# A change to a kernel

A Trainium2 kernel in Tile for eight cores. Each change is traced through the code before it is run; then its result is given, and at the end why.

## The inputs

From the reference program:

~~~python
kernel_name = 'mk_audio_tower_d1_tok_aud1d512_400009'
~~~

The reference program's inputs, by name, type and shape, before any split over the cores:

~~~text
x: bfloat16 [32, 160000]
L0_attn_W_Q: bfloat16 [8, 512, 64]
L0_attn_W_K: bfloat16 [8, 512, 64]
L0_attn_W_V: bfloat16 [8, 512, 64]
L0_attn_W_G: bfloat16 [512, 512]
L0_attn_W_O: bfloat16 [512, 512]
L0_attn_gn_weight: bfloat16 [512]
L0_attn_gn_bias: bfloat16 [512]
L0_ffn_W: bfloat16 [256, 512]
L0_ffn_B_param: bfloat16 [256, 512]
L0_ffn_attn_cos: bfloat16 [256, 512]
L0_ffn_attn_sin: bfloat16 [256, 512]
L0_ffn_proj_cos_w: bfloat16 [512, 256]
L0_ffn_proj_sin_w: bfloat16 [512, 256]
~~~

## The kernel

This version passes the check below.

~~~python
import math
from contextlib import ExitStack
import numpy as np
import ml_dtypes
from concourse import mybir
import concourse.bass as bass
BF = mybir.dt.bfloat16
F32 = mybir.dt.float32
I32 = mybir.dt.int32
I16 = mybir.dt.int16
ACT = mybir.ActivationFunctionType
ALU = mybir.AluOpType
AX = mybir.AxisListType.X
NB, S, D, H, DH, NN = 4, 313, 512, 8, 64, 256
P = 105
SP = 315
TP = 106
FC = np.array([0.0, 0.1532, 0.2637, 0.3713, 0.4763, 0.5776, 0.6745, 0.7654, 0.8473, 0.9168, 0.9685, 0.9965])
FS = np.array([0.1111, 0.2217, 0.3315, 0.4394, 0.5444, 0.646, 0.7424, 0.8305, 0.9064, 0.9641, 0.9959])
NE, NO = len(FC), len(FS)
NK = NE + NO
NJ = 16
XMAX = math.sqrt(511.0)
TURN = 65536.0
def input_shard_spec():
    r = ("core_a", "core_b", "hbm")
    return {
        "x": (r, None),
        "L0_ffn_W": (None, r),
        "L0_ffn_B_param": (None, r),
        "L0_ffn_attn_cos": (None, r),
        "L0_ffn_attn_sin": (None, r),
    }
def _interp():
    xs = XMAX * np.cos(np.linspace(0, np.pi / 2, 700))
    w = np.sin(np.linspace(0, np.pi / 2, 500))
    pts, mats = [], []
    for f, nodes, off in ((np.cos, FC, 0.0), (np.sin, FS, 0.5)):
        target = f(np.outer(xs, w))
        lw = np.linalg.lstsq(f(np.outer(xs, nodes)), target, rcond=None)[0]
        xj = (np.arange(NJ) + off) / (NJ - 0.5) * XMAX * 1.5
        b = f(np.outer(xj, w))
        c = np.linalg.solve(b @ b.T + (7e-5) ** 2 * len(w) * np.eye(NJ), b @ lw.T)
        pts.append(xj)
        mats.append(c)
    return pts, mats
def _consts():
    k = np.arange(D)[:, None].astype(np.float64)
    t = np.arange(D)[None, :].astype(np.float64)
    dct = np.cos(np.pi * (2.0 * t + 1.0) * k / (2.0 * D)) * np.sqrt(2.0 / D)
    dct[0] = np.sqrt(1.0 / D)
    sv = (np.arange(0, DH, 2) + 0.4 * DH) / (1.4 * DH)
    pos = np.arange(SP).astype(np.float64)
    scale = sv[None, :] ** (pos / 512.0)[:, None]
    inv = 1.0 / 10000.0 ** (np.arange(DH // 2) / (DH // 2))
    ang = pos[:, None] * inv[None, :]
    tabs = []
    for sc in (scale, 1.0 / scale):
        for fn in (np.cos, np.sin):
            tabs.append(np.tile((fn(ang) * sc).T, (4, 1)))
    xpos = np.stack(tabs, axis=1)
    gam = 1.0 - np.exp(np.linspace(math.log(1.0 / 32), math.log(1.0 / 512), H))
    dist = np.abs(np.arange(5 * P)[None, :] - 2 * P - np.arange(P)[:, None])
    dm = gam[None, :, None] ** dist[:, None]
    pts, mats = _interp()
    cm = np.zeros((32, NK))
    cm[:NJ, :NE] = mats[0]
    cm[NJ:, NE:] = mats[1]
    sc = np.concatenate(pts) / (2 * np.pi)
    ph = np.concatenate([np.full(NJ, 0.25), np.zeros(NJ)])
    fconst = np.concatenate([np.tile(cm, (4, 1)), np.tile(sc, 4)[:, None], np.tile(ph, 4)[:, None], 6.283185 * np.tile(ph, 4)[:, None], np.eye(128)], axis=1)
    bf = lambda a: np.ascontiguousarray(a).astype(ml_dtypes.bfloat16)
    return dict(
        dct=bf(dct.T),
        xpos=bf(xpos),
        dm=bf(dm),
        ident=bf(np.eye(128)),
        fconst=np.ascontiguousarray(fconst).astype(np.float32),
    )
def kernel(tc, ins, outs):
    nc = tc.nc
    V, A, G, T = nc.vector, nc.scalar, nc.gpsimd, nc.tensor
    out = outs[0]
    groups = [list(range(8))]
    cst = {k: nc.inline_tensor(v, name=k) for k, v in _consts().items()}
    MF = NK * 2 * 128
    wall = nc.dram_tensor("wall", [2, 8, 64, MF], BF)
    wdr = nc.dram_tensor("wdr", [128, 128], F32)
    gath = [[nc.dram_tensor("gath%d_%d" % (b, t), [P, 8, D], BF) for t in range(3)] for b in range(NB - 1)]
    left, right = ExitStack(), ExitStack()
    def pool(name, bufs, side="left"):
        return (left if side == "left" else right).enter_context(tc.sbuf_pool(name=name, bufs=bufs, side=side, reuse_waits="tile"))
    with left:
        keep, k2, small = pool("keep", 1), pool("k2", 2), pool("small", 4)
        wa, a2, a1, b2, b1 = pool("wa", 1, "right"), pool("a2", 2, "right"), pool("a1", 1, "right"), pool("b2", 2, "right"), pool("b1", 1, "right")
        psc = left.enter_context(tc.psum_pool(name="psc", bufs=2, reuse_waits="tile"))
        pg = left.enter_context(tc.psum_pool(name="pg", bufs=2, reuse_waits="tile"))
        pacc = left.enter_context(tc.psum_pool(name="pacc", bufs=4, reuse_waits="tile"))
        prep_stack = ExitStack()
        prep = prep_stack.enter_context(tc.sbuf_pool(name="prep", bufs=4))
        prep1 = prep_stack.enter_context(tc.sbuf_pool(name="prep1", bufs=1))
        early = [True]
        turn = {"g": 0, "sc": 0}
        def bank(shape, dt, name, kind="g"):
            own = pg if kind == "g" else psc
            turn[kind] += 1
            if early[0] and turn[kind] % 4 >= 2:
                return pacc.tile(shape, dt, name=name + "_e", tag="acc")
            return own.tile(shape, dt, name=name, tag=kind)
        def load_x(b):
            xn_ = a2.tile([P, 3, D], BF, name="xnat")
            G.memset(xn_[:, 2], 0.0)
            nc.sync.dma_start(out=xn_[:, 0:2], in_=ins["x"][b, 0:2 * P * D].rearrange("(t p d) -> p t d", p=P, d=D))
            nc.sync.dma_start(out=xn_[0:102, 2], in_=ins["x"][b, 2 * P * D:312 * D].rearrange("(p d) -> p d", d=D))
            nc.sync.dma_start(out=xn_[102:103, 2, 0:256], in_=ins["x"][b:b + 1, 312 * D:160000])
            return xn_
        def load_heads(nm):
            raw = prep.tile([128, H, 4, DH], BF, name="wraw", tag="wr", bufs=3)
            nc.sync.dma_start(out=raw[:].rearrange("p h a e -> p h (a e)"), in_=ins[nm][:, :, :].rearrange("h (p a) e -> p h (a e)", a=4))
            return raw
        nat = prep1.tile([128, 4, 2, 64], BF, name="nat")
        nats = ("L0_ffn_W", "L0_ffn_B_param", "L0_ffn_attn_cos", "L0_ffn_attn_sin")
        for i in range(4):
            nc.sync.dma_start(out=nat[:, i], in_=ins[nats[i]][:, :].rearrange("(j n) d -> n j d", j=2))
        ident = keep.tile([128, 128], BF, name="ident")
        nc.scalar.dma_start(out=ident[:], in_=cst["ident"][:, :])
        x0 = load_x(0)
        dct = wa.tile([128, 4, D], BF, name="dct")
        nc.scalar.dma_start(out=dct[:], in_=cst["dct"][:, :].rearrange("(p a) k -> p a k", a=4))
        fconst = keep.tile([128, NK + 3 + 128], F32, name="fconst")
        nc.scalar.dma_start(out=fconst[:], in_=cst["fconst"][:, :])
        identf = fconst[:, NK + 3:]
        qraw = load_heads("L0_attn_W_Q")
        kraw = load_heads("L0_attn_W_K")
        xpos = wa.tile([128, 4, SP], BF, name="xpos")
        nc.sync.dma_start(out=xpos[:], in_=cst["xpos"][:, :, :])
        wg = wa.tile([128, 4, D], BF, name="wg")
        dm = wa.tile([P, H, 5 * P], BF, name="dm")
        wo = wa.tile([128, 4, D], BF, name="wo")
        gnb = keep.tile([128, 2, 4], BF, name="gnb")
        pnat = prep1.tile([128, 2, 4, NN], BF, name="pnat")
        vraw_ = []
        def late_loads():
            vraw_.append(load_heads("L0_attn_W_V"))
            nc.sync.dma_start(out=wg[:], in_=ins["L0_attn_W_G"][:, :].rearrange("(p a) k -> p a k", a=4))
            nc.sync.dma_start(out=dm[:], in_=cst["dm"][:, :, :])
            nc.sync.dma_start(out=wo[:], in_=ins["L0_attn_W_O"][:, :].rearrange("(a p) k -> p a k", p=128))
            nc.sync.dma_start(out=gnb[:, 0], in_=ins["L0_attn_gn_weight"][:].rearrange("(a p) -> p a", p=128))
            nc.sync.dma_start(out=gnb[:, 1], in_=ins["L0_attn_gn_bias"][:].rearrange("(a p) -> p a", p=128))
            nc.sync.dma_start(out=pnat[:, 0], in_=ins["L0_ffn_proj_cos_w"][:, :].rearrange("(a p) n -> p a n", p=128))
            nc.sync.dma_start(out=pnat[:, 1], in_=ins["L0_ffn_proj_sin_w"][:, :].rearrange("(a p) n -> p a n", p=128))
        wv = wa.tile([128, 4, H, DH], BF, name="wv")
        wq = wa.tile([128, 4, 2, 2, 4, 32], BF, name="wq")
        wk = wa.tile([128, 4, 2, 2, 4, 32], BF, name="wk")
        gn = keep.tile([128, 2, 4], F32, name="gn")
        pbufs = [wa.tile([P, 3, SP], BF, name="pb%d" % i) for i in range(4)]
        projT = keep.tile([128, 4, D], BF, name="projT")
        bias = keep.tile([128, 4], F32, name="bias")
        ones = keep.tile([128, 1], BF, name="ones")
        s = keep.tile([128, 4, SP], BF, name="s")
        def prepare_weights():
            for raw, dst in ((qraw, wq), (kraw, wk)):
                for a in range(4):
                    for e in range(2):
                        G.tensor_copy(dst[:, a, e], raw[:, :, a].rearrange("p (g h) (i e) -> p g h i e", g=2, e=2)[:, :, :, :, e])
            for pb in pbufs:
                G.memset(pb[:, :, S:SP], 0.0)
            V.memset(ones[:], 1.0)
            V.memset(s[:, :, S:SP], 0.0)
        def prepare_wv():
            vraw = vraw_[0]
            vr = vraw[:].rearrange("p h a e -> p (h a) e")
            vm = small.tile([128, 32], F32, name="vm")
            V.reduce_sum(vm[:], vr, axis=AX)
            V.tensor_scalar(vm[:], vm[:], 1.0 / DH, None, ALU.mult)
            for a in range(4):
                G.tensor_tensor(wv[:, a], vraw[:, :, a], vm[:].rearrange("p (h a) -> p a h", a=4)[:, a].unsqueeze(2).to_broadcast([128, H, DH]), ALU.subtract)
        ph_e, ph_s = [], []
        dep = mybir.DependencyInfo(mybir.DependencyClass.NoSync, mybir.DependencyReason.DATA)
        def after(inst, others):
            for o in others:
                tc.add_manual_dep(inst.ins, o.ins.name, dep, reason="activation table phase")
            return inst
        def new_phase():
            ph_e.append([])
            ph_s.append([])
        def in_e(inst):
            if len(ph_s) > 1:
                after(inst, ph_s[-2])
            ph_e[-1].append(inst)
        def in_s(inst):
            after(inst, ph_e[-1])
            ph_s[-1].append(inst)
        def rstd_of(var, shape):
            n = shape[1]
            ve = small.tile(shape, F32, name="ve%d" % n)
            V.tensor_scalar(ve[:], var, 1e-5, None, ALU.add)
            r = small.tile(shape, F32, name="rs%d" % n)
            V.tensor_scalar(r[:].bitcast(I32), ve[:].bitcast(I32), -0.5, 1597463007.0, ALU.mult, ALU.add)
            q = small.tile(shape, F32, name="rq%d" % n)
            for _ in range(3):
                V.tensor_tensor(q[:], r[:], r[:], ALU.mult)
                V.scalar_tensor_tensor(q[:], q[:], -0.5, ve[:], ALU.mult, ALU.mult)
                V.scalar_tensor_tensor(r[:], q[:], 1.5, r[:], ALU.add, ALU.mult)
            return r
        def transposed(dst, src):
            for j in range(2):
                ps = bank([128, 2, 3, TP], BF, name="tp")
                for a in range(2):
                    for t in range(3):
                        T.transpose(ps[:, a, t, 0:P], src[:, t].rearrange("s (p a) -> s a p", a=4)[:, 2 * j + a], ident[:P, :P])
                A.activation(dst[:, 2 * j:2 * j + 2].rearrange("p a (t q) -> p a t q", t=3), ps[:, :, :, 0:P], ACT.Copy)
                yield 0.35, 1.2 * j, 1.0
        def layernorm_stats(src, tag):
            mv = small.tile([P, 3, 2], F32, name="mv" + tag)
            for t in range(3):
                st = small.tile([P, 6], F32, name="st" + tag)
                V.bn_stats(st[:], src[:, t])
                V.bn_aggr(mv[:, t], st[:])
            r = rstd_of(mv[:, :, 1], [P, 3])
            return mv, r
        def front(b, xn_, res):
            xT = a1.tile([128, 4, SP], BF, name="xT")
            yield from transposed(xT, xn_)
            h = b2.tile([P, 3, D], F32, name="h")
            for t in range(3):
                ps = bank([128, D], F32, name="mm")
                for a in range(4):
                    T.matmul(ps[:P], lhsT=xT[:, a, t * P:(t + 1) * P], rhs=dct[:, a], start=a == 0, stop=a == 3)
                A.activation(h[:, t], ps[:P], ACT.Copy)
                if t < 2:
                    yield 1.05, 0.0, 0.9
            mv, r = layernorm_stats(h, "1")
            xln = a1.tile([P, 3, D], BF, name="xln")
            for t in range(3):
                V.tensor_scalar(xln[:, t], h[:, t], mv[:, t, 0:1], r[:, t:t + 1], ALU.subtract, ALU.mult)
            yield 1.05, 8.0, 0.9
            yield None
            xnT = a1.tile([128, 4, SP], BF, name="xnT")
            yield from transposed(xnT, xln)
            qk = []
            for wi, w in enumerate((wq, wk)):
                raw = a1.tile([128, 2, 2, SP], BF, name="qkraw")
                for e in range(2):
                    for g in range(2):
                        ps = bank([128, D], F32, name="mm")
                        for a in range(4):
                            T.matmul(ps[:, :SP], lhsT=w[:, a, e, g].rearrange("p h i -> p (h i)"), rhs=xnT[:, a], start=a == 0, stop=a == 3)
                        A.activation(raw[:, e, g], ps[:, :SP], ACT.Copy)
                        yield 0.65, 0.0, 0.7
                pc = a1.tile([128, 2, 2, SP], BF, name="pc")
                pq = a1.tile([128, 2, 2, SP], BF, name="pq")
                flat = lambda ap: ap.rearrange("p e g s -> p (e g) s")
                V.tensor_tensor(flat(pc[:]), flat(raw[:]), xpos[:, 2 * wi].unsqueeze(1).to_broadcast([128, 4, SP]), ALU.mult)
                V.tensor_tensor(flat(pq[:]), flat(raw[:]), xpos[:, 2 * wi + 1].unsqueeze(1).to_broadcast([128, 4, SP]), ALU.mult)
                dst = a2.tile([128, 2, 2, SP], BF, name="qk%d" % wi)
                E = G if wi else V
                E.tensor_tensor(dst[:, 0], pc[:, 0], pq[:, 1], ALU.subtract)
                E.tensor_tensor(dst[:, 1], pc[:, 1], pq[:, 0], ALU.add)
                qk.append(dst)
            yield None
            v = b2.tile([P, 3, H, DH], BF, name="v")
            for t in range(3):
                ps = bank([128, D], F32, name="mm")
                for a in range(4):
                    T.matmul(ps[:P], lhsT=xnT[:, a, t * P:(t + 1) * P], rhs=wv[:, a].rearrange("p h e -> p (h e)"), start=a == 0, stop=a == 3)
                A.activation(v[:, t].rearrange("p h e -> p (h e)"), ps[:P], ACT.Copy)
                yield 1.05, 0.0, 0.9
            res += [h, qk[0], qk[1], v, xnT]
        def swish(xnT, sw):
            for m in range(4):
                ps = bank([128, D], F32, name="mm")
                for a in range(4):
                    T.matmul(ps[:, :SP], lhsT=wg[:, a, m * 128:(m + 1) * 128], rhs=xnT[:, a], start=a == 0, stop=a == 3)
                th = b1.tile([128, SP], F32, name="th")
                in_e(A.activation(th[:], ps[:, :SP], ACT.Tanh, scale=0.5))
                V.scalar_tensor_tensor(sw[:, m], th[:], 1.0, ps[:, :SP], ALU.add, ALU.mult)
                yield 0.65, 0.0, 1.0
        def scores(pr, q, k, sm):
            g, hh0 = pr // 2, 2 * (pr % 2)
            nm = small.tile([P, 2, 3], F32, name="nm")
            for t in range(3):
                pss = [bank([128, D], F32, name="sc", kind="sc") for _ in range(2)]
                for e in range(2):
                    for j in range(2):
                        r0 = 32 * (hh0 + j)
                        T.matmul(pss[j][:P, :S], lhsT=q[r0:r0 + 32, e, g, t * P:(t + 1) * P], rhs=k[r0:r0 + 32, e, g, 0:S], start=e == 0, stop=e == 1)
                for j in range(2):
                    hd = 2 * pr + j
                    V.reduce_max(nm[:, j, t:t + 1], pss[j][:P, :S], axis=AX, negate=True)
                    in_e(A.activation(pbufs[hd % 4][:, t, 0:S], pss[j][:P, :S], ACT.Exp, bias=nm[:, j, t:t + 1], accum_out=sm[:, t, hd:hd + 1]))
                yield 0.8, -1.0, 0.0
        def pv(pr, v, yu):
            ptds = []
            for hd in (2 * pr, 2 * pr + 1):
                pb = pbufs[hd % 4]
                pt = bank([P, 3, 3, TP], BF, name="pt")
                for tt in range(3):
                    for t in range(3):
                        T.transpose(pt[:, 2 - tt, t, 0:P], pb[:, t, tt * P:(tt + 1) * P], ident[:P, :P])
                ptd = a2.tile([P, 3, SP], BF, name="ptd")
                d0 = dm[:, hd, 0:P]
                win = bass.AP(d0.tensor, d0.offset, [d0.ap[0], [P, 3], [P, 3], [1, P]])
                V.tensor_tensor(ptd[:].rearrange("p a (t q) -> p a t q", t=3), pt[:, :, :, 0:P], win, ALU.mult)
                ptds.append(ptd)
                yield 0.5, 1.3 * (hd % 2), 1.5
            yp = bank([128, 3, 2, DH], F32, name="yp")
            for j, hd in enumerate((2 * pr, 2 * pr + 1)):
                for t in range(3):
                    for tt in range(3):
                        T.matmul(yp[:P, t, j], lhsT=ptds[j][:, 2 - tt, t * P:(t + 1) * P], rhs=v[:, tt, hd], start=tt == 0, stop=tt == 2)
            V.tensor_copy(yu[:, :, 2 * pr:2 * pr + 2], yp[:P])
            yield 1.0, 0.0, 0.9
        def tail(h, yu, sm, sw, x2T, h2a):
            yuf = yu[:].rearrange("p t h e -> p (t h) e")
            smf = sm[:].rearrange("p t h -> p (t h)")
            ri = small.tile([P, 24], F32, name="ri")
            V.reciprocal(ri[:], smf)
            sq = b1.tile([P, 24, DH], BF, name="sq")
            V.tensor_tensor(sq[:], yuf, yuf, ALU.mult)
            va = small.tile([P, 24], F32, name="va")
            V.reduce_sum(va[:], sq[:], axis=AX)
            V.tensor_tensor(va[:], va[:], ri[:], ALU.mult)
            V.scalar_tensor_tensor(va[:], va[:], 1.0 / DH, ri[:], ALU.mult, ALU.mult)
            rg = rstd_of(va[:], [P, 24])
            V.tensor_tensor(rg[:], rg[:], ri[:], ALU.mult)
            yn = b1.tile([P, 3, D], BF, name="yn")
            G.tensor_tensor(yn[:].rearrange("p t (h e) -> p (t h) e", h=H), yuf, rg[:].unsqueeze(2).to_broadcast([P, 24, DH]), ALU.mult)
            yield 0.0, 11.0, 0.0
            zT = b1.tile([128, 4, SP], BF, name="zT")
            for j in range(2):
                ps = bank([128, 2, 3, TP], BF, name="tp")
                for a in range(2):
                    for t in range(3):
                        T.transpose(ps[:, a, t, 0:P], yn[:, t, (2 * j + a) * 128:(2 * j + a + 1) * 128], ident[:P, :P])
                    m = 2 * j + a
                    A.activation(zT[:, m].rearrange("p (t q) -> p t q", t=3), ps[:, a, :, 0:P], ACT.Identity, scale=gn[:, 0, m:m + 1], bias=gn[:, 1, m:m + 1])
                yield 0.35, 0.0, 1.6
            V.tensor_tensor(zT[:], zT[:], sw[:], ALU.mult)
            yield 0.0, 2.5, 0.0
            for t in range(3):
                ps = bank([128, D], F32, name="mm")
                for a in range(4):
                    T.matmul(ps[:P], lhsT=zT[:, a, t * P:(t + 1) * P], rhs=wo[:, a], start=a == 0, stop=a == 3)
                V.tensor_tensor(h[:, t], ps[:P], h[:, t], ALU.add)
                yield 1.05, 0.0, 1.0
            mv, r = layernorm_stats(h, "2")
            A.activation(h2a[:], h[:], ACT.Copy)
            for t in range(3):
                V.tensor_scalar(h[:, t], h[:, t], mv[:, t, 0:1], r[:, t:t + 1], ALU.subtract, ALU.mult)
            yield 0.0, 7.5, 0.0
            for a in range(4):
                ps = bank([128, D], F32, name="mm")
                for t in range(3):
                    T.transpose(ps[:, t * P:(t + 1) * P], h[:, t, a * 128:(a + 1) * 128], identf[:P, :P])
                A.activation(x2T[:, a], ps[:, :SP], ACT.Copy)
                yield 0.7, 0.0, 0.8
        def tables():
            mine = prep1.tile([128, NK, 2, 128], BF, name="mine")
            nt = nat[:].rearrange("p i j d -> p i (j d)")
            w0 = prep1.tile([128, 128], F32, name="w0")
            V.scalar_tensor_tensor(w0[:], nt[:, 0], -1.0, nt[:, 0], ALU.mult, ALU.max)
            V.tensor_scalar(w0[:], w0[:], 1.0, None, ALU.add)
            V.reciprocal(w0[:], w0[:])
            nc.sync.dma_start(out=wdr[:, :], in_=w0[:])
            trig = prep1.tile([128, 2, 128], F32, name="trig")
            for i, ph in enumerate((0.25, 0.0)):
                y = prep1.tile([128, 128], F32, name="by%d" % i)
                V.tensor_scalar(y[:], nt[:, 1], 1.0 / (2 * math.pi), ph, ALU.mult, ALU.add)
                yi = prep1.tile([128, 128], I32, name="byi%d" % i)
                V.tensor_copy(yi[:], y[:])
                V.tensor_tensor(y[:], y[:], yi[:], ALU.subtract)
                in_s(A.activation(trig[:, i], y[:], ACT.Sin, scale=6.283185))
            oms = []
            for c in range(4):
                om = prep.tile([128, 8, 128], F32, name="om")
                omf = om[:].rearrange("p c d -> p (c d)")
                src = wdr[:, :].rearrange("(g c n) d -> c g (n d)", g=4, c=4)[c]
                for g in range(4):
                    nc.sync.dma_start(out=omf[32 * g:32 * g + 32], in_=src[g:g + 1].to_broadcast([32, 1024]))
                oi = prep1.tile([128, 1024], I32, name="oi")
                V.tensor_scalar(oi[:], omf, fconst[:, NK:NK + 1], fconst[:, NK + 1:NK + 2], ALU.mult, ALU.add)
                V.scalar_tensor_tensor(omf, omf, fconst[:, NK:NK + 1], oi[:], ALU.mult, ALU.subtract)
                in_s(A.activation(omf, omf, ACT.Sin, scale=6.283185, bias=fconst[:, NK + 2:NK + 3]))
                oms.append(om)
            yield
            ab = prep1.tile([128, 4, 128], F32, name="ab")
            V.tensor_tensor(ab[:, 0], nt[:, 2], trig[:, 0], ALU.mult)
            V.tensor_tensor(ab[:, 1], nt[:, 3], trig[:, 1], ALU.mult)
            V.scalar_tensor_tensor(ab[:, 2], nt[:, 2], -1.0, trig[:, 1], ALU.mult, ALU.mult)
            V.tensor_tensor(ab[:, 3], nt[:, 3], trig[:, 0], ALU.mult)
            abT = prep1.tile([128, 4, 128], F32, name="abT")
            ps = bank([128, 4, 128], F32, name="ps_ab")
            for q in range(4):
                T.transpose(ps[:, q], ab[:, q], identf)
            V.tensor_copy(abT[:], ps[:])
            for c in range(4):
                om = oms[c]
                for g in range(4):
                    ps = bank([128, 8, NK], F32, name="ps_l")
                    for n in range(8):
                        T.matmul(ps[:, n], lhsT=om[32 * g:32 * g + 32, n], rhs=fconst[32 * g:32 * g + 32, 0:NK], start=True, stop=True)
                    n0 = 32 * g + 8 * c
                    for (k0, k1, q) in ((0, NE, 0), (NE, NK, 2)):
                        kn = k1 - k0
                        V.tensor_tensor(
                            mine[:, k0:k1, :, n0:n0 + 8],
                            ps[:, :, k0:k1].rearrange("p n k -> p k n").unsqueeze(2).to_broadcast([128, kn, 2, 8]),
                            abT[:, q:q + 2, n0:n0 + 8].unsqueeze(1).to_broadcast([128, kn, 2, 8]),
                            ALU.mult)
                if c == 1:
                    yield
            with tc.collective(replica_groups=groups, shared_outs=[wall[:, :, :, :]], sems=1) as cc:
                (recv,) = cc.sems
                inc = cc.remote_dma_broadcast_einops(wall[:, :, :, :], mine[:].rearrange("p k o n -> p (k o n)"), remote_sem=recv, repeat="R (j d) f -> S j R d f", sizes={"j": 2})
                cc.wait_inc(recv, inc, acquire=[wall[:, :, :, :]])
            V.tensor_scalar(gn[:], gnb[:], 0.5, None, ALU.mult)
            for o in range(2):
                for hf in range(2):
                    ps = bank([128, 4, 128], BF, name="ps_pr")
                    for a in range(4):
                        T.transpose(ps[:, a], pnat[:, o, a, hf * 128:(hf + 1) * 128], ident[:])
                    V.tensor_copy(projT[:, o * 2 + hf].rearrange("p (a d) -> p a d", a=4), ps[:])
        def wtile(k, src_pool):
            t = src_pool.tile([128, 2, 4, 256], BF, name="wk%d" % k if src_pool is not wf_[0] else "wk")
            nc.sync.dma_start(out=t[:].rearrange("p j g f -> p (j g) f"), in_=wall[:, :, :, k * 256:(k + 1) * 256].rearrange("j r d f -> (j r d) f").rearrange("(x p) f -> p x f", p=128))
            return t
        wf_ = []
        class Ffn:
            def __init__(self, b, x2T, h2a, tiles, wres, gdst):
                self.b, self.x2T, self.h2a, self.tiles, self.wres, self.gdst = b, x2T, h2a, tiles, wres, gdst
                self.q0 = tiles[0] * P
                q1 = min((tiles[-1] + 1) * P, SP)
                self.n, self.nr = q1 - self.q0, min(q1, S) - self.q0
                self.kf, self.units, self.ready, self.acc = 1, 0, {}, None
                self.f, self.w = {}, {}
            def outstanding(self):
                return self.kf - 1 - self.units // 4
            def feat(self, now):
                k, n, q0 = self.kf, self.n, self.q0
                wf, ff, ev = wf_
                fr, ph = (FC[k], 0.25) if k < NE else (FS[k - NE], 0.0)
                u = ff.tile([128, 4, n], I32, name="u", tag="u", bufs=2)
                V.tensor_scalar(u[:], self.x2T[:, :, q0:q0 + n], float(fr / (2 * math.pi) * TURN), ph * TURN, ALU.mult, ALU.add)
                f = ff.tile([128, 4, n], BF, name="f", tag="f")
                in_s(A.activation(f[:].rearrange("p g s -> p (g s)"), u[:].rearrange("p g s -> p (g s)").bitcast(I16)[:, ::2], ACT.Sin, scale=6.283185 / TURN))
                self.f[k], self.ready[k] = f, now
                self.kf += 1
            def unit(self):
                k, g = self.units // 4 + 1, self.units % 4
                if self.acc is None:
                    if self.b == 0:
                        t0 = wtile(0, wf_[0])
                        bps = bank([128, 4, 4], F32, name="bps")
                        for m in range(4):
                            for gg in range(4):
                                T.matmul(bps[:, m, 0:1], lhsT=t0[:, m % 2, gg, 128 * (m // 2):128 * (m // 2) + 128], rhs=ones[:], start=gg == 0, stop=gg == 3)
                        V.tensor_copy(bias[:], bps[:, :, 0])
                    self.acc = [pacc.tile([128, D], F32, name="acc", tag="acc") for m in range(4)]
                if g == 0:
                    self.wt = self.wres[k] if self.wres else wtile(k, wf_[0])
                for m in range(4):
                    T.matmul(self.acc[m][:, :self.nr], lhsT=self.wt[:, m % 2, g, 128 * (m // 2):128 * (m // 2) + 128], rhs=self.f[k][:, g, :self.nr], start=(k == 1 and g == 0), stop=(k == NK - 1 and g == 3))
                self.units += 1
            def finish(self):
                wf, ff, ev = wf_
                b, acc, q0, nr, tiles, gdst, h2a = self.b, self.acc, self.q0, self.nr, self.tiles, self.gdst, self.h2a
                for m in range(4):
                    if m % 2:
                        A.activation(s[:, m, q0:q0 + nr], acc[m][:, :nr], ACT.Identity, bias=bias[:, m:m + 1])
                    else:
                        V.tensor_scalar(s[:, m, q0:q0 + nr], acc[m][:, :nr], bias[:, m:m + 1], None, ALU.add)
                with tc.collective(replica_groups=groups, shared_outs=[gdst[t][:, :, :] for t in tiles], sems=len(tiles)) as cc:
                    for i, t in enumerate(tiles):
                        ps = bank([128, D], F32, name="po")
                        for m in range(4):
                            T.matmul(ps[:P], lhsT=s[:, m, t * P:(t + 1) * P], rhs=projT[:, m], start=m == 0, stop=m == 3)
                        si = ev.tile([P, D], F32, name="si", bufs=2)
                        in_s(A.activation(si[:], ps[:P], ACT.Silu))
                        ot = ev.tile([P, D], BF, name="ot%d" % t)
                        V.tensor_tensor(ot[:], si[:], h2a[:, t], ALU.add)
                        inc = cc.remote_dma_broadcast_einops(gdst[t][:, :, :], ot[:], remote_sem=cc.sems[i], repeat="R p f -> S p R f")
                        cc.wait_inc(cc.sems[i], inc, acquire=[gdst[t][:, :, :]])
                for t in tiles:
                    rows = P if t < 2 else S - 2 * P
                    nc.sync.dma_start(out=out.rearrange("(r c) s d -> c s r d", c=NB)[b, t * P:t * P + rows], in_=gdst[t][:rows])
        ffq = []
        clock = {"pe": 0.0, "act": 0.0}
        banks = [0.0] * 2
        KT = (NK - 1) * 4
        def drain(it, stop=False):
            for y in it:
                if y is None and stop:
                    return
        def chunk(it):
            for y in it:
                if y is None:
                    return
                yield y
        def chain(*its):
            for it in its:
                yield from it
        def fill(keep_k):
            if not ffq:
                return False
            F = ffq[0]
            if F.units + 4 * keep_k >= KT or F.units // 4 + 1 >= F.kf or F.ready[F.units // 4 + 1] > clock["pe"]:
                return False
            F.unit()
            clock["pe"] += 0.65 * F.nr / S
            if F.units == KT:
                F.finish()
                ffq.pop(0)
                clock["pe"] += 4.0
            return True
        def feats(depth):
            if ffq:
                F = ffq[0]
                while F.kf < NK and F.outstanding() < depth:
                    clock["act"] = max(clock["act"], clock["pe"] + 0.9) + 1.2
                    F.feat(clock["act"] + 0.3)
        def run(scoring, streams, keep_k):
            live = [[scoring, 0.0, True]] + [[x, 0.0, False] for x in streams]
            clock["act"] = max(clock["act"], clock["pe"]) + 1.3
            open_s = False
            while live:
                if not open_s and not any(x[2] for x in live):
                    open_s = True
                    clock["act"] += 1.3
                if open_s:
                    feats(7)
                best = None
                for x in live:
                    if max(x[1], 0.0 if x[2] else banks[0]) <= clock["pe"]:
                        best = x
                        break
                if best is None:
                    if fill(keep_k):
                        continue
                    best = min(live, key=lambda x: max(x[1], 0.0 if x[2] else banks[0]))
                    clock["pe"] = max(clock["pe"], best[1], 0.0 if best[2] else banks[0])
                try:
                    cost, delay, evac = next(best[0])
                except StopIteration:
                    live.remove(best)
                    continue
                clock["pe"] += cost
                if delay < 0:
                    clock["act"] = max(clock["act"], clock["pe"] + 0.6) + 1.05
                    best[1] = clock["act"] + 0.1
                else:
                    best[1] = clock["pe"] + delay
                if evac:
                    banks.pop(0)
                    banks.append(clock["pe"] + evac)
                    clock["act"] += 0.3
            feats(7)
        new_phase()
        cur, nxt = [], []
        fg = front(0, x0, cur)
        drain(fg, True)
        prepare_weights()
        tg = tables()
        drain(tg, True)
        drain(fg, True)
        late_loads()
        drain(tg)
        prepare_wv()
        drain(fg)
        prev = None
        with tc.manual_schedule(engines={mybir.EngineType.PE}):
            for b in range(NB):
                h, q, k, v, xnT = cur
                nxt = []
                sm = small.tile([P, 3, H], F32, name="sm")
                sw = None
                for pr in range(4):
                    new_phase()
                    if b == 1 and pr == 1:
                        early[0] = False
                    sc = scores(pr, q, k, sm)
                    if pr == 0:
                        st = [chain(pv(3, prev[0], prev[1]), tail(*prev[2]))] if prev else []
                        run(sc, st, 0)
                        if prev:
                            while ffq:
                                feats(7)
                                clock["pe"] += 0.0 if fill(0) else 0.2
                            ffq.append(Ffn(b - 1, prev[2][4], prev[2][5], [0, 1, 2], None, gath[b - 1]))
                        fg = front(b + 1, load_x(b + 1), nxt) if b + 1 < NB else iter(())
                        yu = b1.tile([P, 3, H, DH], BF, name="yu")
                    else:
                        if pr == 1:
                            sw = b1.tile([128, 4, SP], BF, name="sw")
                            sc = chain(swish(xnT, sw), sc)
                        run(sc, [pv(pr - 1, v, yu), chunk(fg)], 7)
                    if b == 0 and pr == 1:
                        prep_stack.close()
                        wf_ += [pool("wf", 4), pool("ff", 8), pool("ev", 1)]
                x2T = k2.tile([128, 4, SP], F32, name="x2T")
                h2a = k2.tile([P, 3, D], BF, name="h2a")
                prev = (v, yu, (h, yu, sm, sw, x2T, h2a))
                cur = nxt
            new_phase()
            run(iter(()), [chain(pv(3, prev[0], prev[1]), tail(*prev[2]))], 0)
            right.close()
            res = pool("res", 1, "right")
            wres = [None] + [wtile(k, res) for k in range(1, NK)]
            every = [res.tile([P, 8, D], BF, name="every%d" % t) for t in range(3)]
            for tiles in ([0, 1], [2]):
                ffq.append(Ffn(NB - 1, x2T, h2a, tiles, wres, every))
            while ffq:
                feats(7)
                clock["pe"] += 0.0 if fill(0) else 0.2
        right.close()
~~~

## The check

Each version is built for the chip and then run in the instruction-level simulator with its race detector on. The run must end, and the outputs must be finite and agree with the reference within bounds. A version can fail by a data race, a semaphore race, a deadlock, NaN or inf, wrong values, a read of memory that it has not written, or a refusal by the build. The simulator fills memory that was never written with NaN and refuses most reads of bytes that still belong to an earlier tile. Tile gives a tile its slot at its first write; tiles of one tag take their slots in the order in which the code first writes them, while other ready work may be reordered; a deadlock over slots is found when the kernel is built. The race detector takes semaphore waits and drains, with what follows from them, as order. Queue order serves between TensorE's matmuls and transposes, except in the row-tile case below; on another engine it does not order a compute instruction's write after an earlier compute instruction's read, whatever the distance. It also counts as data races, when nothing orders them, two engines on one PSUM bank and 32-partition quadrant, reads included; two matmuls from different row tiles of one tiling mode into one bank and quadrant; and two Pool instructions in which different Q7 cores both read or both write the same 16 partitions, the cores being counted from each operand's start partition. A wait on an engine's compute instruction covers its earlier compute instructions. Most reads of SBUF or PSUM bytes last written under another tensor's name are refused, padding included.

## Change 1, to the kernel above

~~~diff
--- before.py
+++ after.py
@@ -171,7 +171,7 @@
             vraw = vraw_[0]
             vr = vraw[:].rearrange("p h a e -> p (h a) e")
             vm = small.tile([128, 32], F32, name="vm")
-            V.reduce_sum(vm[:], vr, axis=AX)
+            after(V.reduce_sum(vm[:], vr, axis=AX), early_ln)
             V.tensor_scalar(vm[:], vm[:], 1.0 / DH, None, ALU.mult)
             for a in range(4):
                 G.tensor_tensor(wv[:, a], vraw[:, :, a], vm[:].rearrange("p (h a) -> p a h", a=4)[:, a].unsqueeze(2).to_broadcast([128, H, DH]), ALU.subtract)
@@ -219,10 +219,11 @@
                 V.bn_aggr(mv[:, t], st[:])
             r = rstd_of(mv[:, :, 1], [P, 3])
             return mv, r
+        early_ln = []
         def front(b, xn_, res):
             xT = a1.tile([128, 4, SP], BF, name="xT")
             yield from transposed(xT, xn_)
-            h = b2.tile([P, 3, D], F32, name="h")
+            h = b2.tile([P, 3, D], F32, name="h", bufs=3)
             for t in range(3):
                 ps = bank([128, D], F32, name="mm")
                 for a in range(4):
@@ -233,7 +234,9 @@
             mv, r = layernorm_stats(h, "1")
             xln = a1.tile([P, 3, D], BF, name="xln")
             for t in range(3):
-                V.tensor_scalar(xln[:, t], h[:, t], mv[:, t, 0:1], r[:, t:t + 1], ALU.subtract, ALU.mult)
+                xi = V.tensor_scalar(xln[:, t], h[:, t], mv[:, t, 0:1], r[:, t:t + 1], ALU.subtract, ALU.mult)
+            if b == 0:
+                early_ln.append(xi)
             yield 1.05, 8.0, 0.9
             yield None
             xnT = a1.tile([128, 4, SP], BF, name="xnT")
@@ -254,7 +257,7 @@
                 V.tensor_tensor(flat(pc[:]), flat(raw[:]), xpos[:, 2 * wi].unsqueeze(1).to_broadcast([128, 4, SP]), ALU.mult)
                 V.tensor_tensor(flat(pq[:]), flat(raw[:]), xpos[:, 2 * wi + 1].unsqueeze(1).to_broadcast([128, 4, SP]), ALU.mult)
                 dst = a2.tile([128, 2, 2, SP], BF, name="qk%d" % wi)
-                E = G if wi else V
+                E = G if wi and b else V
                 E.tensor_tensor(dst[:, 0], pc[:, 0], pq[:, 1], ALU.subtract)
                 E.tensor_tensor(dst[:, 1], pc[:, 1], pq[:, 0], ALU.add)
                 qk.append(dst)
@@ -272,7 +275,7 @@
                 ps = bank([128, D], F32, name="mm")
                 for a in range(4):
                     T.matmul(ps[:, :SP], lhsT=wg[:, a, m * 128:(m + 1) * 128], rhs=xnT[:, a], start=a == 0, stop=a == 3)
-                th = b1.tile([128, SP], F32, name="th")
+                th = b1.tile([128, SP], F32, name="th", bufs=2)
                 in_e(A.activation(th[:], ps[:, :SP], ACT.Tanh, scale=0.5))
                 V.scalar_tensor_tensor(sw[:, m], th[:], 1.0, ps[:, :SP], ALU.add, ALU.mult)
                 yield 0.65, 0.0, 1.0
@@ -378,12 +381,12 @@
                 src = wdr[:, :].rearrange("(g c n) d -> c g (n d)", g=4, c=4)[c]
                 for g in range(4):
                     nc.sync.dma_start(out=omf[32 * g:32 * g + 32], in_=src[g:g + 1].to_broadcast([32, 1024]))
-                oi = prep1.tile([128, 1024], I32, name="oi")
+                oi = prep1.tile([128, 1024], I32, name="oi", bufs=1)
                 V.tensor_scalar(oi[:], omf, fconst[:, NK:NK + 1], fconst[:, NK + 1:NK + 2], ALU.mult, ALU.add)
-                V.scalar_tensor_tensor(omf, omf, fconst[:, NK:NK + 1], oi[:], ALU.mult, ALU.subtract)
+                last_om = V.scalar_tensor_tensor(omf, omf, fconst[:, NK:NK + 1], oi[:], ALU.mult, ALU.subtract)
                 in_s(A.activation(omf, omf, ACT.Sin, scale=6.283185, bias=fconst[:, NK + 2:NK + 3]))
                 oms.append(om)
-            yield
+            yield None
             ab = prep1.tile([128, 4, 128], F32, name="ab")
             V.tensor_tensor(ab[:, 0], nt[:, 2], trig[:, 0], ALU.mult)
             V.tensor_tensor(ab[:, 1], nt[:, 3], trig[:, 1], ALU.mult)
@@ -393,7 +396,8 @@
             ps = bank([128, 4, 128], F32, name="ps_ab")
             for q in range(4):
                 T.transpose(ps[:, q], ab[:, q], identf)
-            V.tensor_copy(abT[:], ps[:])
+            after(V.tensor_copy(abT[:], ps[:]), [last_om])
+            yield 0.7
             for c in range(4):
                 om = oms[c]
                 for g in range(4):
@@ -408,13 +412,13 @@
                             ps[:, :, k0:k1].rearrange("p n k -> p k n").unsqueeze(2).to_broadcast([128, kn, 2, 8]),
                             abT[:, q:q + 2, n0:n0 + 8].unsqueeze(1).to_broadcast([128, kn, 2, 8]),
                             ALU.mult)
-                if c == 1:
-                    yield
+                    yield 1.8
             with tc.collective(replica_groups=groups, shared_outs=[wall[:, :, :, :]], sems=1) as cc:
                 (recv,) = cc.sems
                 inc = cc.remote_dma_broadcast_einops(wall[:, :, :, :], mine[:].rearrange("p k o n -> p (k o n)"), remote_sem=recv, repeat="R (j d) f -> S j R d f", sizes={"j": 2})
                 cc.wait_inc(recv, inc, acquire=[wall[:, :, :, :]])
             V.tensor_scalar(gn[:], gnb[:], 0.5, None, ALU.mult)
+            yield 0.0
             for o in range(2):
                 for hf in range(2):
                     ps = bank([128, 4, 128], BF, name="ps_pr")
@@ -502,7 +506,9 @@
                 yield from it
         def fill(keep_k):
             if not ffq:
-                return False
+                cost = next(tg, None)
+                clock["pe"] += cost or 0.0
+                return cost is not None
             F = ffq[0]
             if F.units + 4 * keep_k >= KT or F.units // 4 + 1 >= F.kf or F.ready[F.units // 4 + 1] > clock["pe"]:
                 return False
@@ -514,16 +520,27 @@
                 clock["pe"] += 4.0
             return True
         def feats(depth):
-            if ffq:
-                F = ffq[0]
-                while F.kf < NK and F.outstanding() < depth:
+            for F in ffq[:2]:
+                depth -= F.outstanding()
+            for F in ffq[:2]:
+                while F.kf < NK and depth > 0:
+                    depth -= 1
                     clock["act"] = max(clock["act"], clock["pe"] + 0.9) + 1.2
                     F.feat(clock["act"] + 0.3)
-        def run(scoring, streams, keep_k):
-            live = [[scoring, 0.0, True]] + [[x, 0.0, False] for x in streams]
+        def flush(F):
+            while F in ffq:
+                feats(7)
+                clock["pe"] += 0.0 if fill(0) else 0.2
+        carried = []
+        def run(scoring, streams, keep_k, carry=False):
+            live = [[scoring, 0.0, True]] + carried + [[x, 0.0, False] for x in streams]
+            carried.clear()
             clock["act"] = max(clock["act"], clock["pe"]) + 1.3
             open_s = False
             while live:
+                if carry and len(live) == 1 and not live[0][2]:
+                    carried.append(live[0])
+                    break
                 if not open_s and not any(x[2] for x in live):
                     open_s = True
                     clock["act"] += 1.3
@@ -564,10 +581,16 @@
         drain(tg, True)
         drain(fg, True)
         late_loads()
-        drain(tg)
         prepare_wv()
         drain(fg)
         prev = None
+        ffs = []
+        def start_ffn(b, args):
+            ffs.append(Ffn(b, args[4], args[5], [0, 1, 2], None, gath[b]))
+            ffq.append(ffs[-1])
+            early[0] = False
+            return
+            yield
         with tc.manual_schedule(engines={mybir.EngineType.PE}):
             for b in range(NB):
                 h, q, k, v, xnT = cur
@@ -576,25 +599,22 @@
                 sw = None
                 for pr in range(4):
                     new_phase()
-                    if b == 1 and pr == 1:
-                        early[0] = False
                     sc = scores(pr, q, k, sm)
                     if pr == 0:
-                        st = [chain(pv(3, prev[0], prev[1]), tail(*prev[2]))] if prev else []
-                        run(sc, st, 0)
-                        if prev:
-                            while ffq:
-                                feats(7)
-                                clock["pe"] += 0.0 if fill(0) else 0.2
-                            ffq.append(Ffn(b - 1, prev[2][4], prev[2][5], [0, 1, 2], None, gath[b - 1]))
+                        if len(ffs) > 1:
+                            flush(ffs[-2])
+                        run(sc, [chain(pv(3, prev[0], prev[1]), tail(*prev[2]), start_ffn(b - 1, prev[2]))] if prev else [], 0, carry=True)
                         fg = front(b + 1, load_x(b + 1), nxt) if b + 1 < NB else iter(())
-                        yu = b1.tile([P, 3, H, DH], BF, name="yu")
+                        yu = None
                     else:
                         if pr == 1:
-                            sw = b1.tile([128, 4, SP], BF, name="sw")
-                            sc = chain(swish(xnT, sw), sc)
-                        run(sc, [pv(pr - 1, v, yu), chunk(fg)], 7)
+                            yu = b1.tile([P, 3, H, DH], BF, name="yu", bufs=2)
+                            sw = b1.tile([128, 4, SP], BF, name="sw", bufs=2)
+                        swg = [swish(xnT, sw)] if pr == 1 else []
+                        run(chain(*swg, sc), [pv(pr - 1, v, yu), chunk(fg)], 0)
                     if b == 0 and pr == 1:
+                        while fill(0):
+                            pass
                         prep_stack.close()
                         wf_ += [pool("wf", 4), pool("ff", 8), pool("ev", 1)]
                 x2T = k2.tile([128, 4, SP], F32, name="x2T")
@@ -602,6 +622,7 @@
                 prev = (v, yu, (h, yu, sm, sw, x2T, h2a))
                 cur = nxt
             new_phase()
+            flush(ffs[-2])
             run(iter(()), [chain(pv(3, prev[0], prev[1]), tail(*prev[2]))], 0)
             right.close()
             res = pool("res", 1, "right")
~~~

### Trace

1. The diff in order.
- `prepare_wv`: the reduction gets a NoSync edge from `early_ln`.
- `front`: `h` goes to 3 slots, the last `xln` instruction for b=0 is recorded, and the b=0 key rotation moves from Pool to Vector.
- `swish`: `th` gets 2 slots.
- `tables`: `oi` is still 1 slot, `abT` gets an edge from `last_om`, and the yields are numbered so the rest can run piecewise.
- `fill`: with an empty `ffq` it advances `tg`.
- `feats`: it covers two Ffn objects. `flush` and `carried` are new.
- Main: `drain(tg)` is gone, `start_ffn` ends the tail chain, and `yu` and `sw` get 2 slots and are made at pr=1.

2. Does SBUF still fit? Bytes per partition, padded to 32:
- keep: 256+640+32+4096+32+32+32+2528 = 7648.
- k2: (5056+3072)·2 = 16256.
- small: 960·4 = 3840.
- prep: 16384+12288 = 28672.
- prep1: 1024+4096+11776+512+1024+2048+4096+2048+2048 = 28672.
- wa: 24576+2528+8416+7680 = 43200.
- a2: 10048·2 = 20096. a1: 15712.
- b2: 18432+6144 = 24576.
- b1: 2560+5056+6144+3072+3072+2528 = 22432.

The sum is 211104. The Trainium skill's SBUF page gives about 208 KiB usable, so about 1,700 bytes are left. Later, wf+ff+ev take 16384+20224+7168 = 43776 in place of prep's 57344. After `right.close()`, the res pool (22·4096+24576 = 114688) meets a small left side. It fits, narrowly.

3. Is `tables` finished before its pool closes? `drain(tg, True)` stops at `yield None`, after all Sin work and the `om` loads. The remaining yields are 0.7, sixteen of 1.8, and 0.0. `fill` returns `cost is not None`, so 0.0 still counts as progress. `while fill(0): pass` exhausts it after pr=1 of b=0, before `prep_stack.close()`. `ffq` is empty then, because `start_ffn` first runs in b=1. After exhaustion `next(tg, None)` gives None and `run` moves its clock on. The collective, `gn` and `projT` are thus all written before the first tail, `wtile` or `finish` reads them.

4. Can the new edges form a cycle? `early_ln` is filled in front's first chunk, drained before `prepare_wv`. `last_om` precedes the `abT` copy in code. The resumed part of `tables` contains no `in_s`. The flush before pr=0 calls `in_s` in a fresh phase; its Sin instructions depend only on earlier `ph_e` members, and later `in_e` calls depend on `ph_s[-2]`. Every edge points backwards in code.

5. Could the carried stream read probabilities already overwritten? `pv(3)` of b-1 reads `pbufs[2]` and `pbufs[3]`; `scores(1)` of b writes those two. From clock p in pr=0: score 0 ends at p+0.8 and the next is due at p+2.55. In that gap hd 6 issues at about p+0.8 and hd 7 at about p+1.3, given a free bank. Score 1 ends at p+3.35, then `yp` at p+3.35. Score 2 is due at about p+5.1. If a bank is late or a fill pushes the clock, each score still waits at least 1.75 after its issue, and a ready stream goes before a fill. Three such gaps cover the three pv steps. The carry condition `not live[0][2]` also needs scoring ended, and in pr=1 four `swish` steps precede any score. Only tail work carries over.

6. Do the overlapping lifetimes have slots? During b=1, pr=1, the tail of batch 0 still holds h(0), with h(1) alive and front(2) writing h(2): three tiles, three slots. h(3) is written in b=2, pr=1, and takes h(0)'s slot; tail 0 ended in b=1, pr=1, because that run does not carry. `sw(0)` with `sw(1)`, and `yu(0)` with `yu(1)`, take two each. v(b+1) appears in the third chunk, at pr=3, after v(b-1)'s last use. xnT(b+1) is written at pr=2, after `swish(b)`. `yn`, `sq`, `zT` serve one tail at a time. The `ve3`/`rs3` values are consumed before their generator yields. All closed.

7. Two Ffn objects alive: does `f` exceed 8 slots, or x2T its 2?
- `feats` subtracts both outstanding counts from 7, then serves the first to NK before the second, so at most 7 of 8 `f` slots are held, in consumption order.
- x2T has 2 slots. Tail 2 (b=3, pr=0) writes x2T(0)'s slot, and `flush(ffs[-2])` with ffs=[F0,F1] finishes F0 just before. At the end, flush with [F0,F1,F2] finishes F1 before tail 3 writes x2T(1)'s slot. `h2a` follows the same count.
- F2 may outlive `right.close()`, but it reads only wf, ff, ev, k2 and keep, all on the left.

8. PSUM: could early tiles of tag "acc" collide with accumulators? `start_ffn` clears `early[0]` in the step that appends F0, and F0's `acc` tiles are made at its first `unit`. Early tiles were all written before that; their evacuations do not depend on F0. F1 creates its four only once it is `ffq[0]`, after F0's `finish`. The `tables` matmuls use row tiles 32g, but each g writes its own bank tile. The PSUM page of the Trainium skill makes different row tiles in one bank the hazard; a reused bank waits on its evacuation.

9. Operands: the b=0 key rotation on Vector reads `pc[:, 0]` and `pq[:, 1]`, both bf16 in SBUF from partition 0, so the two inputs share a start quadrant, as the Vector page asks. Tile orders readers of `qk1` on the new engine. `bias` and `gath[b]` indices run over 0, 1, 2 for `start_ffn`, and `gath` has three lists; the last batch uses `every`.

10. Weighing: no step ended in a failure. The thinnest margin is SBUF at about 1,700 bytes under the limit. The riskiest new access is `scores(1)` overwriting `pbufs[2:4]` beside a carried stream, closed by the carry test `len(live) == 1 and not live[0][2]` together with the score delays. The forecast is a pass, with the space margin as the main doubt.

Verdict before the run: it passes the check (chance of passing: 75 in 100).

### Result

The version passed the check.

## Why change 1 passed

A near version deadlocked:

~~~text
concourse.bass_interp.DeadlockException: Deadlock detected!
Tile wk_1796 (needed by I-1797, InstDMACopy from kernel.py::430) is waiting for a slot of tag 'wk' (without tag= or offset=, a tile's tag is its name) of pool 'wf' (bufs=4); all of that tag's slots are held by wk_1550, wk_1574, wk_1629, wk_1721.
Tile h_1420 (needed by I-1426, InstActivation from kernel.py::231) is waiting for a slot of tag 'h' (without tag= or offset=, a tile's tag is its name) of pool 'b2' (bufs=2); all of that tag's slots are held by h_189, h_672.
[cut]
~~~

From that version to this one:

~~~diff
--- before.py
+++ after.py
@@ -224,5 +224,5 @@
             xT = a1.tile([128, 4, SP], BF, name="xT")
             yield from transposed(xT, xn_)
-            h = b2.tile([P, 3, D], F32, name="h")
+            h = b2.tile([P, 3, D], F32, name="h", bufs=3)
             for t in range(3):
                 ps = bank([128, D], F32, name="mm")
@@ -382,5 +382,5 @@
                 for g in range(4):
                     nc.sync.dma_start(out=omf[32 * g:32 * g + 32], in_=src[g:g + 1].to_broadcast([32, 1024]))
-                oi = prep1.tile([128, 1024], I32, name="oi", bufs=2)
+                oi = prep1.tile([128, 1024], I32, name="oi", bufs=1)
                 V.tensor_scalar(oi[:], omf, fconst[:, NK:NK + 1], fconst[:, NK + 1:NK + 2], ALU.mult, ALU.add)
                 last_om = V.scalar_tensor_tensor(omf, omf, fconst[:, NK:NK + 1], oi[:], ALU.mult, ALU.subtract)
~~~

The easiest place to break is `h`. `run(..., 0, carry=True)` lets tail 0 pass into b=1, pr=1, where `chunk(fg)` starts `front(2)`. Tail 0 still reads and rewrites h(0) down to its last `T.transpose(... h[:, t, ...], identf[:P, :P])`. h(1) stays live for its own residual add, and `front(2)` writes a third tile. `bufs=3` gives each its slot. h(3) comes in b=2, pr=1, when tail 0 has ended, because the pr=1 run does not carry.

With two slots the near version stopped: h_1420, written by the Activation I-1426, waits while h_189 and h_672 hold both slots of `b2`. They are likely h(2), h(0) and h(1). The PE order is fixed by `tc.manual_schedule`. The waiting evacuation likely keeps PSUM banks that later front matmuls need, and these stand ahead of the tail's last transposes, which would free h(0). The wk_1796 wait is likely a consequence, since TensorE must consume the four held `wk` tiles; the cut list does not show the whole cycle.

The earlier kernel needed only two slots: its pr=0 run finished the tail before `front(b + 1)` was made. The rule comes from the code and the message: live tiles of a tag need that many slots.

On a chip. No chip run of this version is shown, and a pass in the simulator leaves that open.

The trace in hindsight. Step 6 decided it: "three tiles, three slots" is what the near version lacked. Step 10 ranked `pbufs` as riskiest instead; that path has no failing run behind it.

Step 2 is false in "wf+ff+ev take 16384+20224+7168 = 43776": it drops the `u` tiles, 2·5056 = 10112, so the total is 53888, still under 57344. The 211104 recounts correctly, so the build settles the space doubt.

Step 4 is false in "depend only on earlier `ph_e` members": in the pr=0 flush `ph_e[-1]` is the new empty list, so those Sin instructions get no such edge. Step 9 is false in "`bias` and `gath[b]` indices run over 0, 1, 2" as far as `bias` goes: `bias[:, m:m + 1]` is indexed by `m`, 0 to 3, and the batch only decides, by `self.b == 0`, which Ffn writes it.

The build also settles the doubt over the two live Ffn objects.

To carry over. When a stream is carried past the point where the next one starts, count for each tag it reads the tiles live together, and check that the fixed TensorE order does not put the new tile's work ahead of the reads that free the old one.
